# A change to a kernel

A Trainium2 kernel in raw Bass. Each change is traced through the code before it is run; then its result is given, and at the end why.

## The inputs

From the reference program:

~~~python
kernel_name = 'mk_sandwich_d1_jaxref_r8_cf1b76'
~~~

The reference program's inputs, by name, type and shape:

~~~text
L0_attn_x: float32 [16, 256, 256]
L0_attn_W_Q: float32 [16, 256, 128]
L0_attn_W_K: float32 [16, 256, 128]
L0_attn_W_V: float32 [16, 256, 128]
L0_attn_W_O: float32 [16, 128, 256]
L0_attn_b_Q: float32 [16, 128]
L0_attn_b_K: float32 [16, 128]
L0_attn_b_V: float32 [16, 128]
L0_attn_b_O: float32 [256]
L0_ffn_gate_W_packed: int32 [2048, 128]
L0_ffn_gate_scales: float32 [2048, 8]
L0_ffn_up_W_packed: int32 [2048, 128]
L0_ffn_up_scales: float32 [2048, 8]
L0_ffn_down_W_packed: int32 [256, 1024]
L0_ffn_down_scales: float32 [256, 64]
~~~

## The kernel

This version passes the check below. Parts that the changes do not touch are left out, as marked.

~~~python
import concourse.bass as bass
from concourse import mybir
from contextlib import ExitStack
F32 = mybir.dt.float32
F32R = mybir.dt.float32r
I32 = mybir.dt.int32
F16 = mybir.dt.float16
ALU = mybir.AluOpType
ACT = mybir.ActivationFunctionType
P = 128
D = 256
KT = D // P
HEADS = 16
E = 128
SEQ = 256
CHUNK = 512
TT = CHUNK // P
TOKENS = 16 * SEQ
NCH = TOKENS // CHUNK
HG = 4
EPS = 1e-5
MASKED = -100000.0 * float(E) ** 0.5
SCALE = float(E) ** -0.5
# ... lines 24 to 29 stand in the diff
    def __init__(self, sem, value=0):
        self.sem, self.value = sem, value
    def add(self, ins, by=1):
# ... lines 33 to 39 stand in the diff
        def sem(name):
            return ctx.enter_context(nc.semaphore(name))
        wq_p = [sb(f"wq_{s}", [P, HEADS, KT, E], F32R) for s in ("hi", "lo")]
# ... lines 43 to 49 stand in the diff
        bias_v = sb("bias_v", [P, HEADS])
        bias_o = sb("bias_o", [P, D])
        mask = sb("mask", [P, SEQ])
        ident = sb("ident", [P, P])
        power = sb("power", [P, TT])
        x_in = sb("x_in", [P, TT, D])
        x_res = sb("x_res", [P, TT, D])
        xn = sb("xn", [P, TT, D])
        xnT = [sb(f"xnT_{s}", [P, KT, CHUNK], F32R) for s in ("hi", "lo")]
# ... lines 59 to 67 stand in the diff
        stats = sb("stats", [P, TT, 6])
        mv = sb("mv", [P, TT, 2])
        var_eps = sb("var_eps", [P, TT])
        rstd = sb("rstd", [P, TT])
        token = sb("token", [P, 2])
        FB, UB = 3, 3
        fbank = [ctx.enter_context(nc.psum_tensor(f"fbank{i}", [P, 512], F32)) for i in range(FB)]
        ubank = [ctx.enter_context(nc.psum_tensor(f"ubank{i}", [P, 512], F32)) for i in range(UB)]
        obank = [ctx.enter_context(nc.psum_tensor(f"obank{i}", [P, 2, D], F32)) for i in range(2)]
# ... lines 77 to 82 stand in the diff
        s_res_used = sem("residual_added")
        s_stored = sem("x1_stored")
        s_var = sem("variance_ready")
        s_rstd = sem("rstd_ready")
        s_pool = sem("pool_chain")
        s_xn = sem("xn_ready")
# ... lines 89 to 98 left out
        s_out = sem("out_ready")
        s_out_used = sem("out_evacuated")
# ... lines 101 to 116 stand in the diff
        FULL0 = KT + 2
        def step_plan(j):
            plan = [("q", j + 1), ("k", j + 1)]
            if j == HEADS - 2:
                plan += [("xT", kt) for kt in range(KT)]
            plan += [("pT", j)]
            if j % HG == 0:
# ... lines 124 to 132 left out
        for j, what in order:
            if what[0] in FULLS:
                group = j // HG if what[0] == "v" else 0
                place[what + (group,)] = len(place)
        assert len(place) == FPC
        def full_index(kind, n, group=0):
            return place[(kind, n, group)]
        block = ctx.enter_context(nc.Block())
# ... lines 141 to 175 stand in the diff
                if bias is None:
                    return act.activation(dst, bank, ACT.Copy)
                return act.activation(dst, bank, ACT.Identity, bias=bias)
            def full(n, dst, bank, bias=None):
                act.wait_ge(s_full, n + 1)
# ... lines 181 to 187 stand in the diff
                               scale=-1.0, accum_out=sums[i][b][:, 1:2]).then_inc(s_exp, 1)
            for kt in range(KT):
                full(kt, xnT[0][:, kt, :], fbank[kt % FB][:])
            act.wait_ge(s_bias, 64)
            full(KT, qT[0][0][:], fbank[KT % FB][:], bias_q[:, 0:1])
# ... lines 193 to 201 stand in the diff
                        n = c * FPC + (FULL0 + i)
                        h = m % HEADS
                        if kind == "q":
                            full(n, qT[h % 2][0][:], bank, bias_q[:, h:h + 1])
                        elif kind == "k":
                            full(n, kT[h % 2][0][:], bank, bias_k[:, h:h + 1])
                        elif kind == "v":
                            full(n, v[0][:, m, :], bank)
                        elif kind == "z":
# ... lines 211 to 213 left out
                    elif kind == "pT":
                        for b in range(2):
# ... lines 216 to 224 stand in the diff
                nc.tensor.matmul(out, a[0], b[0], start=start, stop=False, skip_group_check=skip)
                nc.tensor.matmul(out, a[0], b[1], start=False, stop=False, skip_group_check=skip)
                return nc.tensor.matmul(out, a[1], b[0], start=False, stop=stop,
                                        skip_group_check=skip)
# ... lines 229 to 241 left out
            def scores(i, b, bank):
                q, k = qT[i], kT[i]
                o = b * SEQ
                three(bank[:, 0:P], [p[:, o:o + P] for p in q], [p[:, o:o + P] for p in k],
                      True, True)
                three(bank[:, P:384], [p[:, o + P:o + SEQ] for p in q],
                      [p[:, o:o + SEQ] for p in k], True, True).then_inc(s_scores, 1)
            pe.wait_ge(s_const, 3)
            pe.wait_ge(s_xn, 1)
# ... lines 251 to 257 stand in the diff
                    bank_free(n)
                for kt in range(KT):
                    last = three(fbank[n % FB][:], [p[:, 0, kt, :] for p in w],
                                 [p[:, kt, :] for p in xnT], kt == 0, kt == KT - 1)
# ... lines 262 to 265 left out
            with pe.Fori(0, NCH) as c:
                base = c * FPC
                for j, what in order:
                    kind, m = what
                    if kind in FULLS:
                        i = full_index(kind, m, j // HG if kind == "v" else 0)
                        bank = fbank[(FULL0 + i) % FB]
                        n = base + (FULL0 + i)
# ... lines 274 to 280 stand in the diff
                    elif kind == "xT":
                        bank_free(n)
                        if m == 0:
                            pe.wait_ge(s_xn, c + 2)
# ... lines 285 to 291 stand in the diff
                                         [p[:, kt, m * P:(m + 1) * P] for p in xnT],
                                         [p[:, j:j + HG, kt, :] for p in wv_p],
                                         kt == 0, kt == KT - 1)
                        last.then_inc(s_full, 1)
                    elif kind == "scores":
                        pe.wait_ge(s_lo, base + (FULL0 + full_index("k", m) + 1))
                        for b in range(2):
                            u = 2 * m + b
                            if m == HEADS:
                                pe.wait_ge(s_pT_lo, c * UPC + (UPC - 1 + b))
                            elif u >= UB:
                                pe.wait_ge(s_pT_lo, c * UPC + (u - UB + 1))
                            scores(h % 2, b, ubank[(u % UPC) % UB])
                    elif kind == "pT":
# ... lines 306 to 312 stand in the diff
                            nc.tensor.transpose(bank[:, 2 * P:384], pr[:, 2 * P:384],
                                                ident[:]).then_inc(s_pT, 1)
                    elif kind == "z":
                        bank_free(n)
                        if m % HG == 0:
                            pe.wait_ge(s_lo, base + (FULL0 + full_index("v", TT - 1, m // HG) + 1))
                        e0 = (m % HG) * E
                        for b in range(2):
                            pe.wait_ge(s_pT_lo, c * UPC + (2 * m + b + 1))
                            o = b * SEQ
                            three(bank[:, o:o + SEQ], [p[:, 2 * b, e0:e0 + E] for p in v],
                                  [p[:, 0:SEQ] for p in pT[b]], True, False)
                            last = three(bank[:, o + P:o + SEQ],
                                         [p[:, 2 * b + 1, e0:e0 + E] for p in v],
                                         [p[:, SEQ:384] for p in pT[b]], False, True)
                        last.then_inc(s_full, 1)
                    elif kind == "out":
# ... lines 330 to 336 stand in the diff
                                         [p[:, m, :] for p in wo_p],
                                         m == 0 and t % 2 == 0, m == HEADS - 1, skip=True)
                        if m == HEADS - 1:
                            last.then_inc(s_out, 1)
        @block.vector
        def _(dve):
            chain = Tally(s_dve)
            def after(ins, loop=None):
                chain.add(ins)
                dve.wait_ge(s_dve, chain.value if loop is None else loop + chain.value)
            def full(n, dst, hi, bank, bias=None):
                dve.wait_ge(s_hi, n + 1)
                if bias is None:
                    ins = dve.tensor_tensor(dst, bank, hi.bitcast(F32), ALU.subtract)
                else:
                    ins = dve.scalar_tensor_tensor(dst, bank, bias, hi.bitcast(F32),
                                                   ALU.add, ALU.subtract)
                ins.then_inc(s_lo, 1)
            def mask_scores(u, i, b, bank):
                dve.wait_ge(s_scores, u + 1)
# ... lines 357 to 363 stand in the diff
            def normalise(u, i, b, loop):
# ... lines 365 to 371 stand in the diff
                for i in (t, t + 1):
                    last = dve.bn_stats(stats[:, i, :], src[:, i, :])
                after(last, loop)
# ... lines 375 to 384 left out
            def finish_x1(part, c, loop):
# ... lines 386 to 392 left out
                elif part == 4:
                    dve.wait_ge(s_xres, c * 16 + 16)
                    dve.tensor_tensor(xn[:], xn[:], x_res[:], ALU.add).then_inc(s_res_used, 1)
            def norm_next_x(part, c, loop):
                if part in (0, 1):
                    dve.wait_ge(s_x, c * 16 + 32)
                    stats_of(x_in, 2 * part, loop)
                    if part == 1:
                        moments()
                elif part in (2, 3):
                    dve.wait_ge(s_rstd, c * 2 + 3)
                    dve.wait_ge(s_stored, c * 16 + 16)
# ... lines 405 to 410 stand in the diff
                stats_of(x_in, t, None)
            moments()
            dve.wait_ge(s_rstd, 1)
            for t in (0, 2):
                last = standardise(xn, x_in, t)
            last.then_inc(s_xn, 1)
            for kt in range(KT):
                full(kt, xnT[1][:, kt, :], xnT[0][:, kt, :], fbank[kt % FB][:])
            dve.wait_ge(s_bias, 64)
            full(KT, qT[0][1][:], qT[0][0][:], fbank[KT % FB][:], bias_q[:, 0:1])
            full(KT + 1, kT[0][1][:], kT[0][0][:], fbank[(KT + 1) % FB][:], bias_k[:, 0:1])
            dve.wait_ge(s_const, 3)
            for b in range(2):
# ... lines 424 to 430 stand in the diff
                loop = c * per_step
                for j, what in order:
                    kind, m = what
                    h = m % HEADS
                    if kind in FULLS:
                        i = full_index(kind, m, j // HG if kind == "v" else 0)
# ... lines 437 to 442 left out
                        elif kind == "v":
                            full(n, v[1][:, m, :], v[0][:, m, :], bank)
                        elif kind == "z":
                            full(n, zT[1][:], zT[0][:], bank, bias_v[:, h:h + 1])
                            if j < 5:
# ... lines 448 to 453 stand in the diff
                        for b in range(2):
                            u = 2 * m + b
                            dve.wait_ge(s_pT_hi, c * UPC + (u + 1))
                            dve.tensor_tensor(pT[b][1][:], ubank[u % UB][:, 0:384],
                                              pT[b][0][:].bitcast(F32),
                                              ALU.subtract).then_inc(s_pT_lo, 1)
# ... lines 460 to 476 left out
        def _(pool):
# ... lines 478 to 481 left out
            pool.affine_select(out=ident[:], in_=ident[:], compare_op=ALU.not_equal, fill=1.0,
                               base=0, pattern=[[-1, P]], channel_multiplier=1).then_inc(s_const, 1)
# ... lines 484 to 487 left out
            chain = Tally(s_pool, 2)
            def roots(count, loop):
                pool.wait_ge(s_var, count)
                pool.sem_inc(s_pool_held, 1)
                chain.add(pool.tensor_scalar(var_eps[:], mv[:, :, 1], EPS, 1.0, ALU.add, ALU.mult))
# ... lines 493 to 533 stand in the diff
        x_res = sb("x1_res", [P, TT, D])
        xn = sb("x1n", [P, TT, D])
        y = sb("y", [P, TT, D])
        xnT = [sb(f"x1nT_{s}", [P, KT, CHUNK], F32R) for s in ("hi", "lo")]
        sq = [sb(f"sq{i}", [P, CHUNK]) for i in range(2)]
        th = [sb(f"th{i}", [P, CHUNK]) for i in range(2)]
        act_v = [sb(f"inter{i}", [P, CHUNK]) for i in range(2)]
        iT = [[sb(f"iT{i}_{s}", [P, CHUNK], F32R) for s in ("hi", "lo")] for i in range(4)]
        stats = sb("stats2", [P, TT, 6])
        mv = sb("mv2", [P, TT, 2])
        var_eps = sb("var_eps2", [P, TT])
        rstd = sb("rstd2", [P, TT])
        token = sb("token2", [P, 2])
# ... lines 547 to 561 stand in the diff
        s_rstd = sem("rstd2_ready")
        s_xn = sem("x1n_ready")
# ... lines 564 to 572 left out
        s_iT_lo = sem("inter_lo")
        s_down = sem("down_ready")
# ... lines 575 to 591 stand in the diff
            if j == NT - 2:
                return [("xT", 0), ("down", j), ("gu", j + 2)]
            return [("gu", j + 2), ("down", j)]
        order = [(j, what) for j in range(NT) for what in plan(j)]
        block = ctx.enter_context(nc.Block())
# ... lines 597 to 610 stand in the diff
                if c is NCH - 1:
                    sp.dma_start(x_in[:], x1_v[:, 0:TT, :]).then_inc(s_x, 16)
                else:
                    sp.dma_start(x_in[:], x1_v[:, bass.ds((c + 1) * TT, TT), :]).then_inc(s_x, 16)
            def finish(c):
                sp.wait_ge(s_y, c + 1)
                sp.dma_start(out_v[:, bass.ds((c - 1) * TT, TT), :], y[:]).then_inc(s_stored, 16)
            def residual(c):
                sp.dma_start(x_res[:], x1_v[:, bass.ds(c * TT, TT), :]).then_inc(s_xres, 16)
            look_ahead(0)
            sp.wait_ge(s_y, 1)
# ... lines 622 to 630 left out
            sp.wait_ge(s_stored, 16 + NCH * 16)
        @block.scalar
        def _(act):
            def x_hi(kt, count):
                act.wait_ge(s_xT, count)
                act.activation(xnT[0][:, kt, :], (gbank, hbank)[kt][2][:],
                               ACT.Copy).then_inc(s_xT_hi, 1)
            def square(n, j):
                act.wait_ge(s_gu, n + 1)
                act.activation(sq[j % 2][:], gbank[slot(j)][:], ACT.Square).then_inc(s_sq, 1)
            def tanh(n, j):
                act.wait_ge(s_arg, n + 1)
                act.activation(th[j % 2][:], th[j % 2][:], ACT.Tanh,
                               scale=GELU_C * GELU_A).then_inc(s_tanh, 1)
# ... lines 645 to 655 stand in the diff
            tanh(0, 0)
            square(1, 1)
            inter_hi(0, 0)
            tanh(1, 1)
            with act.Fori(0, NCH) as c:
                base = c * NT
# ... lines 662 to 669 left out
                act.wait_ge(s_stored, c * 16 + 16)
# ... lines 671 to 675 left out
        def _(pe):
            def three(out, a, b, start, stop, skip=False):
                nc.tensor.matmul(out, a[0], b[0], start=start, stop=False, skip_group_check=skip)
                nc.tensor.matmul(out, a[0], b[1], start=False, stop=False, skip_group_check=skip)
                return nc.tensor.matmul(out, a[1], b[0], start=False, stop=stop,
                                        skip_group_check=skip)
            def transpose_x(count):
                pe.wait_ge(s_xn, count)
                for kt in range(KT):
                    bank = (gbank, hbank)[kt][2]
                    for t in range(TT):
                        last = nc.tensor.transpose(bank[:, t * P:(t + 1) * P],
                                                   xn[:, t, kt:D:KT], ident[:])
# ... lines 689 to 703 stand in the diff
                base = c * NT
                for j, (kind, m) in order:
                    if kind == "xT":
                        pe.wait_ge(s_inter, base + (m + NT - 1))
                        transpose_x(c + 2)
                    elif kind == "gu":
                        if m == NT:
                            pe.wait_ge(s_xT_lo, c * KT + 2 * KT)
                            pe.wait_ge(s_inter, base + NT)
                        elif 3 <= m < NT:
                            pe.wait_ge(s_inter, base + (m - 2))
                        gate_up(m)
                    else:
                        pe.wait_ge(s_iT_hi, base + (m + 1))
                        pe.wait_ge(s_iT_lo, base + (m + 1))
# ... lines 719 to 727 stand in the diff
        @block.vector
        def _(dve):
            chain = Tally(s_dve)
            def after(ins, loop=None):
                chain.add(ins)
                dve.wait_ge(s_dve, chain.value if loop is None else loop + chain.value)
# ... lines 734 to 747 left out
            def finish_y(part, c, loop):
# ... lines 749 to 756 left out
                else:
                    t = 2 * (part - 4)
                    dve.wait_ge(s_xres, c * 16 + 16)
# ... lines 760 to 763 left out
            def norm_next_x(part, c, loop):
                if part in (0, 1):
                    dve.wait_ge(s_x, c * 16 + 32)
# ... lines 767 to 769 left out
                elif part in (2, 3):
                    dve.wait_ge(s_rstd, c * 2 + 3)
                    last = standardise(xn, x_in, 2 * (part - 2))
                    if part == 3:
                        last.then_inc(s_xn, 1)
            def x_lo(kt, count):
                dve.wait_ge(s_xT_hi, count)
                dve.tensor_tensor(xnT[1][:, kt, :], (gbank, hbank)[kt][2][:],
                                  xnT[0][:, kt, :].bitcast(F32), ALU.subtract).then_inc(s_xT_lo, 1)
            def argument(n, j):
                dve.wait_ge(s_sq, n + 1)
                dve.scalar_tensor_tensor(th[j % 2][:], sq[j % 2][:], 1.0 / GELU_A,
                                         gbank[slot(j)][:], ALU.add, ALU.mult).then_inc(s_arg, 1)
            def gated(n, j, loop):
                dve.wait_ge(s_tanh, n + 1)
                after(dve.scalar_tensor_tensor(act_v[j % 2][:], th[j % 2][:], 1.0,
                                               gbank[slot(j)][:], ALU.add, ALU.mult), loop)
# ... lines 787 to 814 stand in the diff
            dve.wait_ge(s_rstd, 1)
            for t in (0, 2):
                last = standardise(xn, x_in, t)
            last.then_inc(s_xn, 1)
            for kt in range(KT):
                x_lo(kt, kt + 1)
# ... lines 821 to 823 left out
            per_step = NT + 6
            start = chain.value
            with dve.Fori(0, NCH) as c:
                base = c * NT
                loop = c * per_step
                for j, (kind, m) in order:
# ... lines 830 to 832 left out
                    elif kind == "gu":
                        if m >= 2:
                            argument(base + m, m)
                            dve.wait_ge(s_iT_lo, base + (m - 1))
# ... lines 837 to 845 left out
        def _(pool):
            pool.memset(power[:], -0.5).then_inc(s_pool, 1)
            pool.memset(ident[:], 0.0).then_inc(s_const, 1)
            pool.memset(token[:, 1:2], 0.0).then_inc(s_stored, 16)
            pool.wait_ge(s_const, 1)
            pool.affine_select(out=ident[:], in_=ident[:], compare_op=ALU.not_equal, fill=1.0,
                               base=0, pattern=[[-1, P]], channel_multiplier=1).then_inc(s_const, 1)
            chain = Tally(s_pool, 1)
            def roots(count, loop):
                pool.wait_ge(s_var, count)
                pool.sem_inc(s_pool_held, 1)
                chain.add(pool.tensor_scalar(var_eps[:], mv[:, :, 1], EPS, 1.0, ALU.add, ALU.mult))
                pool.wait_ge(s_pool, chain.value if loop is None else loop + chain.value)
                pool.tensor_tensor(rstd[:], var_eps[:], power[:], ALU.pow).then_inc(s_rstd, 1)
            def inter_lo(n, j):
# ... lines 861 to 872 stand in the diff
                base = c * NT
                for j, (kind, m) in order:
                    if kind == "gu":
                        inter_lo(base + (m - 1), m - 1)
                        if j == 1:
                            roots(c * 2 + 2, c * 2)
# ... lines 879 to 919 stand in the diff
~~~

## The check

Each version is built for the chip and then run in the instruction-level simulator with its race detector on. The run must end, and the outputs must be finite and agree with the reference within bounds. A version can fail by a data race, a semaphore race, a deadlock, NaN or inf, wrong values, a read of memory that it has not written, or a refusal by the build. The simulator fills memory that was never written with NaN and refuses most reads of bytes that still belong to an earlier tile.

## Change 1, to the kernel above

~~~diff
--- before.py
+++ after.py
@@ -24,6 +24,8 @@
 MLP = 2048
 NT = MLP // P
 BLK = 32
+PIECES = 3 * NT
+PPS = PIECES // NCH
 GELU_C = 0.7978845608028654
 GELU_A = 0.044715
 class Tally:
@@ -33,7 +35,11 @@
         ins.then_inc(self.sem, by)
         self.value += by
         return self.value
-def attention_phase(nc, x_v, wq, wk, wv, wo, bq, bk, bv, bo, x1_v):
+PAIRS = [pair for h in range(0, HEADS, HG) for pair in (
+    (("q", h), ("k", h)), (("v", h), ("v", h + 1)), (("v", h + 2), ("v", h + 3)),
+    (("q", h + 1), ("k", h + 1)), (("o", h), ("o", h + 1)), (("q", h + 2), ("k", h + 2)),
+    (("q", h + 3), ("k", h + 3)), (("o", h + 2), ("o", h + 3)))]
+def attention_phase(nc, x_v, w_pairs, bq, bk, bv, bo, words_v, scales_v, x1_v, w4_v):
     with ExitStack() as ctx:
         def sb(name, shape, dt=F32):
             return ctx.enter_context(nc.sbuf_tensor(name, shape, dt))
@@ -43,7 +49,7 @@
         wk_p = [sb(f"wk_{s}", [P, HEADS, KT, E], F32R) for s in ("hi", "lo")]
         wv_p = [sb(f"wv_{s}", [P, HEADS, KT, E], F32R) for s in ("hi", "lo")]
         wo_p = [sb(f"wo_{s}", [P, HEADS, D], F32R) for s in ("hi", "lo")]
-        RAW = 3
+        RAW = 2
         raw = sb("w_raw", [P, RAW, 2, D])
         bias_q = sb("bias_q", [P, HEADS])
         bias_k = sb("bias_k", [P, HEADS])
@@ -59,9 +65,14 @@
         qT = [[sb(f"qT{i}_{s}", [P, CHUNK], F32R) for s in ("hi", "lo")] for i in range(2)]
         kT = [[sb(f"kT{i}_{s}", [P, CHUNK], F32R) for s in ("hi", "lo")] for i in range(2)]
         v = [sb(f"v_{s}", [P, TT, HG * E], F32R) for s in ("hi", "lo")]
-        probs = [[sb(f"probs{i}{b}", [P, 384]) for b in range(2)] for i in range(2)]
+        probs = [sb(f"probs{b}", [P, 384]) for b in range(2)]
         pT = [[sb(f"pT{b}_{s}", [P, 384], F32R) for s in ("hi", "lo")] for b in range(2)]
         zT = [sb(f"zT_{s}", [P, CHUNK], F32R) for s in ("hi", "lo")]
+        words = sb("words", [P, P], I32)
+        spread = sb("spread", [P, P], I32)
+        scale = sb("scale", [P, P])
+        w4 = sb("w4", [P, 2, P])
+        w4_p = [[sb(f"w4_{i}{s}", [P, 2, P], F32R) for s in ("hi", "lo")] for i in range(2)]
         nmax = [[sb(f"nmax{i}{b}", [P, 2]) for b in range(2)] for i in range(2)]
         sums = [[sb(f"sums{i}{b}", [P, 2]) for b in range(2)] for i in range(2)]
         rsum = [sb(f"rsum{b}", [P, 2]) for b in range(2)]
@@ -77,6 +88,11 @@
         s_w = [sem(f"w_loaded{i}") for i in range(RAW)]
         s_w_split = sem("w_split")
         s_bias = sem("bias_loaded")
+        s_words = sem("words_loaded")
+        s_w4 = sem("w4_dequantised")
+        s_w4_hi = sem("w4_hi")
+        s_w4_lo = sem("w4_lo")
+        s_w4_stored = sem("w4_stored")
         s_const = sem("const_ready")
         s_x = sem("x_loaded")
         s_xres = sem("x_res_loaded")
@@ -101,16 +117,11 @@
         s_dve_held = sem("dve_held")
         s_pool_held = sem("pool_held")
         s_dve = sem("dve_chain")
-        pairs = []
-        for h in range(0, HEADS, HG):
-            pairs += [((wq, wq_p, h), (wk, wk_p, h)), ((wv, wv_p, h), (wv, wv_p, h + 1)),
-                      ((wv, wv_p, h + 2), (wv, wv_p, h + 3)),
-                      ((wq, wq_p, h + 1), (wk, wk_p, h + 1)), ((wo, wo_p, h), (wo, wo_p, h + 1)),
-                      ((wq, wq_p, h + 2), (wk, wk_p, h + 2)),
-                      ((wq, wq_p, h + 3), (wk, wk_p, h + 3)),
-                      ((wo, wo_p, h + 2), (wo, wo_p, h + 3))]
-        def split_count(w, h):
-            return 1 + [any(m[0] is w and m[2] == h for m in pair) for pair in pairs].index(True)
+        parts_of = {"q": wq_p, "k": wk_p, "v": wv_p, "o": wo_p}
+        def split_count(kind, h):
+            return 1 + [(kind, h) in pair for pair in PAIRS].index(True)
+        W4_SLOTS = [5, 6, 7, 11, 12, 13]
+        assert len(W4_SLOTS) == PPS
         FPC = 2 * HEADS + HEADS + (HEADS // HG) * TT + KT
         assert FPC % FB == 0
         UPC = 2 * HEADS
@@ -141,35 +152,15 @@
         @block.sync
         def _(sp):
             sp.dma_start(x_in[:], x_v[:, 0:TT, :]).then_inc(s_x, 16)
-            for n, pair in enumerate(pairs):
+            for n in range(len(PAIRS)):
                 if n >= RAW:
                     sp.wait_ge(s_w_split, n - RAW + 1)
-                for i, (w, _, h) in enumerate(pair):
-                    if w is wo:
-                        dst, src = raw[:, n % RAW, i, :], w[h, :, :]
-                    else:
-                        dst = raw[:, n % RAW, i, :].rearrange("p (k e) -> p k e", k=KT)
-                        src = w[h, :, :].rearrange("(k p) e -> p k e", p=P)
-                    sp.dma_start(dst, src).then_inc(s_w[n % RAW], 16)
+                sp.dma_start(raw[:, n % RAW], w_pairs[n]).then_inc(s_w[n % RAW], 16)
                 if n == RAW - 1:
-                    sp.dma_start(bias_o[:], bo.partition_broadcast(P)).then_inc(s_bias, 16)
                     for dst, src in ((bias_q, bq), (bias_k, bk), (bias_v, bv)):
                         sp.dma_start(dst[:], src[:, :]).then_inc(s_bias, 16)
-            sp.dma_start(x_res[:], x_v[:, 0:TT, :]).then_inc(s_xres, 16)
-            def finish(c):
-                sp.wait_ge(s_res_used, c + 1)
-                sp.dma_start(x1_v[:, bass.ds(c * TT, TT), :], xn[:]).then_inc(s_stored, 16)
-            with sp.Fori(0, NCH - 1) as c:
-                sp.wait_ge(s_xn, c + 1)
-                sp.dma_start(x_in[:], x_v[:, bass.ds((c + 1) * TT, TT), :]).then_inc(s_x, 16)
-                finish(c)
-                sp.dma_start(x_res[:], x_v[:, bass.ds(c * TT, TT), :]).then_inc(s_xres, 16)
-            sp.wait_ge(s_xn, NCH)
-            sp.dma_start(x_in[:], x_v[:, 0:TT, :]).then_inc(s_x, 16)
-            finish(NCH - 1)
-            sp.dma_start(x_res[:], x_v[:, bass.ds((NCH - 1) * TT, TT), :]).then_inc(s_xres, 16)
-            finish(NCH)
-            sp.wait_ge(s_stored, (NCH + 1) * 16)
+                    sp.dma_start(bias_o[:], bo.partition_broadcast(P)).then_inc(s_bias, 16)
+                    sp.dma_start(x_res[:], x_v[:, 0:TT, :]).then_inc(s_xres, 16)
         @block.scalar
         def _(act):
             def split_hi(dst, bank, bias=None):
@@ -181,7 +172,7 @@
                 split_hi(dst, bank, bias).then_inc(s_hi, 1)
             def exps(u, i, b):
                 act.wait_ge(s_masked, u + 1)
-                pr = probs[i][b]
+                pr = probs[b]
                 act.activation(pr[:, 0:P], pr[:, 0:P], ACT.Exp, bias=nmax[i][b][:, 0:1],
                                scale=-1.0, accum_out=sums[i][b][:, 0:1])
                 act.activation(pr[:, P:384], pr[:, P:384], ACT.Exp, bias=nmax[i][b][:, 1:2],
@@ -193,9 +184,33 @@
             full(KT + 1, kT[0][0][:], fbank[(KT + 1) % FB][:], bias_k[:, 0:1])
             for b in range(2):
                 exps(b, 0, b)
+            def finish(c):
+                act.wait_ge(s_res_used, c + 1)
+                act.dma_start(x1_v[:, bass.ds(c * TT, TT), :], xn[:]).then_inc(s_stored, 16)
+            def w4_store(n, k):
+                act.wait_ge(s_w4_lo, n + 2)
+                for part in range(2):
+                    act.dma_start(w4_v[part][:, bass.ds(n, 1)],
+                                  w4_p[k % 2][part][:].bitcast(F32).unsqueeze(1)).then_inc(s_w4_stored, 16)
+            def w4_hi(n, k):
+                act.wait_ge(s_w4, n + 1)
+                act.wait_ge(s_w4_stored, n * 32 + 32)
+                act.activation(w4_p[k % 2][0][:], w4[:], ACT.Copy).then_inc(s_w4_hi, 1)
+            def w4_load(n):
+                act.dma_start(words[:], words_v[:, bass.ds(n * P, P)]).then_inc(s_words, 16)
+                act.dma_start(scale[:], scales_v[:, bass.ds(n * P, P)].unsqueeze(1).broadcast_to(
+                    [P // 16, 16, P])).then_inc(s_words, 16)
             with act.Fori(0, NCH) as c:
                 for j, what in order:
                     kind, m = what
+                    if kind == "q" and j == 0:
+                        act.wait_ge(s_xn, c + 1)
+                        act.dma_start(x_in[:],
+                                      x_v[:, bass.ds((c + 1) * TT, TT), :]).then_inc(s_x, 16)
+                    if kind == "q" and j == 6:
+                        finish(c)
+                        act.dma_start(x_res[:],
+                                      x_v[:, bass.ds(c * TT, TT), :]).then_inc(s_xres, 16)
                     if kind in FULLS:
                         i = full_index(kind, m, j // HG if kind == "v" else 0)
                         bank = fbank[(FULL0 + i) % FB][:]
@@ -216,9 +231,21 @@
                             u = 2 * m + b
                             act.wait_ge(s_pT, c * UPC + (u + 1))
                             split_hi(pT[b][0][:], ubank[u % UB][:, 0:384]).then_inc(s_pT_hi, 1)
+                        for k, at in enumerate(W4_SLOTS):
+                            if j == at + 2:
+                                w4_store(c * PPS + k, k)
+                        for k, at in enumerate(W4_SLOTS):
+                            if j == at + 1:
+                                w4_hi(c * PPS + k, k)
+                        for k, at in enumerate(W4_SLOTS):
+                            if j == at:
+                                w4_load(c * PPS + k)
                     elif kind == "scores":
                         for b in range(2):
                             exps(c * UPC + (2 * m + b), m % 2, b)
+            finish(NCH)
+            act.wait_ge(s_stored, (NCH + 1) * 16)
+            act.wait_ge(s_w4_stored, (PIECES + 2 - 1) * 32)
         @block.tensor
         def _(pe):
             def three(out, a, b, start, stop, skip=False):
@@ -251,7 +278,7 @@
             for kt in range(KT):
                 transpose_x(kt, kt, fbank[kt % FB])
             pe.wait_ge(s_lo, KT)
-            pe.wait_ge(s_w_split, split_count(wk, 0))
+            pe.wait_ge(s_w_split, split_count("k", 0))
             for m, w in ((0, wq_p), (1, wk_p)):
                 n = KT + m
                 if n >= FB:
@@ -274,7 +301,7 @@
                     h = m % HEADS
                     if kind in ("q", "k"):
                         if kind == "q" and m < HEADS:
-                            pe.wait_ge(s_w_split, split_count(wk, m))
+                            pe.wait_ge(s_w_split, split_count("k", m))
                         if kind == "q" and m == HEADS:
                             pe.wait_ge(s_lo, base + (FULL0 + full_index("xT", KT - 1) + 1))
                         project(n, bank[:], wq_p if kind == "q" else wk_p, h, False)
@@ -285,7 +312,7 @@
                         transpose_x(n, m, bank)
                     elif kind == "v":
                         if m == 0:
-                            pe.wait_ge(s_w_split, split_count(wv, j + HG - 1))
+                            pe.wait_ge(s_w_split, split_count("v", j + HG - 1))
                         bank_free(n)
                         for kt in range(KT):
                             last = three(bank[:].rearrange("p (h e) -> p h e", h=HG),
@@ -306,7 +333,7 @@
                         for b in range(2):
                             u = 2 * m + b
                             bank = ubank[u % UB]
-                            pr = probs[m % 2][b]
+                            pr = probs[b]
                             pe.wait_ge(s_probs, c * UPC + (u + 1))
                             nc.tensor.transpose(bank[:, 0:P], pr[:, 0:P], ident[:])
                             nc.tensor.transpose(bank[:, P:2 * P], pr[:, P:2 * P], ident[:])
@@ -330,7 +357,7 @@
                         pe.wait_ge(s_lo, base + (FULL0 + full_index("z", m) + 1))
                         if m == 0:
                             pe.wait_ge(s_out_used, c + 1)
-                        pe.wait_ge(s_w_split, split_count(wo, m))
+                        pe.wait_ge(s_w_split, split_count("o", m))
                         for t in range(TT):
                             last = three(obank[t // 2][:, t % 2, :],
                                          [p[:, t * P:(t + 1) * P] for p in zT],
@@ -357,7 +384,7 @@
                 dve.sem_inc(s_dve_held, 1)
                 for lo, hi, part in ((0, P, 0), (P, 384, 1)):
                     last = dve.tensor_tensor_reduce(
-                        out=probs[i][b][:, lo:hi], in0=bank[:, lo:hi],
+                        out=probs[b][:, lo:hi], in0=bank[:, lo:hi],
                         in1=mask[:, SEQ - (hi - lo):SEQ], scale=-SCALE, scalar=3.0e38,
                         op0=ALU.add, op1=ALU.min, accum_out=nmax[i][b][:, part:part + 1])
                 last.then_inc(s_masked, 1)
@@ -365,7 +392,7 @@
                 dve.wait_ge(s_exp, u + 1)
                 after(dve.reciprocal(rsum[b][:], sums[i][b][:]), loop)
                 for lo, hi, part in ((0, P, 0), (P, 384, 1)):
-                    last = dve.tensor_scalar_mul(probs[i][b][:, lo:hi], probs[i][b][:, lo:hi],
+                    last = dve.tensor_scalar_mul(probs[b][:, lo:hi], probs[b][:, lo:hi],
                                                  rsum[b][:, part:part + 1])
                 last.then_inc(s_probs, 1)
             def stats_of(src, t, loop):
@@ -405,6 +432,23 @@
                     last = standardise(xn, x_in, 2 * (part - 2))
                     if part == 3:
                         last.then_inc(s_xn, 1)
+            def dequantise(n, loop):
+                dve.wait_ge(s_words, n * 32 + 32)
+                after(dve.tensor_scalar(spread[:], words[:], 0xF0, 12, ALU.bitwise_and,
+                                        ALU.logical_shift_left), loop)
+                after(dve.scalar_tensor_tensor(spread[:], words[:], 0xF, spread[:],
+                                               ALU.bitwise_and, ALU.bitwise_or), loop)
+                dve.tensor_scalar(words[:], spread[:], 0x80008, 12, ALU.bitwise_and,
+                                  ALU.logical_shift_left)
+                after(dve.tensor_scalar(spread[:], spread[:], 0x70007, 9, ALU.bitwise_and,
+                                        ALU.logical_shift_left), loop)
+                after(dve.tensor_tensor(spread[:], spread[:], words[:], ALU.bitwise_or), loop)
+                dve.wait_ge(s_w4_lo, n + 1)
+                pair = spread[:].bitcast(F16).rearrange("p (w r) -> p r w", r=2)
+                for r in range(2):
+                    last = dve.scalar_tensor_tensor(w4[:, r, :], pair[:, r, :], 16384.0,
+                                                    scale[:], ALU.mult, ALU.mult)
+                last.then_inc(s_w4, 1)
             dve.memset(token[:, 0:1], 0.0).then_inc(s_out_used, 1)
             dve.wait_ge(s_x, 16)
             for t in (0, 2):
@@ -424,7 +468,7 @@
                 mask_scores(b, 0, b, ubank[b])
             for b in range(2):
                 normalise(b, 0, b, None)
-            per_step = 2 * HEADS + 6
+            per_step = 2 * HEADS + 6 + 4 * PPS
             start = chain.value
             with dve.Fori(0, NCH) as c:
                 base = c * FPC
@@ -448,6 +492,9 @@
                                 finish_x1(j, c, loop)
                             elif 8 <= j < 12:
                                 norm_next_x(j - 8, c, loop)
+                            for k, at in enumerate(W4_SLOTS):
+                                if j == at:
+                                    dequantise(c * PPS + k, loop)
                         else:
                             full(n, xnT[1][:, m, :], xnT[0][:, m, :], bank)
                     elif kind == "pT":
@@ -493,41 +540,52 @@
                 pool.wait_ge(s_pool, chain.value if loop is None else loop + chain.value)
                 pool.tensor_tensor(rstd[:], var_eps[:], power[:], ALU.pow).then_inc(s_rstd, 1)
             roots(1, None)
-            for n, pair in enumerate(pairs):
-                pool.wait_ge(s_w[n % RAW], 32 * (n // RAW + 1))
+            def w4_lo(n, k):
+                pool.wait_ge(s_w4_hi, n + 1)
+                pool.tensor_tensor(w4_p[k % 2][1][:], w4[:], w4_p[k % 2][0][:].bitcast(F32),
+                                   ALU.subtract).then_inc(s_w4_lo, 1)
+            pool.memset(token[:, 0:1], 0.0).then_inc(s_w4_lo, 1)
+            pool.memset(token[:, 1:2], 0.0).then_inc(s_w4_stored, 32)
+            for n, pair in enumerate(PAIRS):
+                pool.wait_ge(s_w[n % RAW], 16 * (n // RAW + 1))
                 views = []
-                for i, (w, parts, h) in enumerate(pair):
+                for i, (kind, h) in enumerate(pair):
                     src = raw[:, n % RAW, i, :]
-                    if w is not wo:
+                    if kind != "o":
                         src = src.rearrange("p (k e) -> p k e", k=KT)
-                    views.append((src, parts[0][:, h], parts[1][:, h]))
+                    views.append((src, parts_of[kind][0][:, h], parts_of[kind][1][:, h]))
                 for src, hi, lo in views:
                     chain.add(pool.tensor_copy(hi, src))
                 pool.wait_ge(s_pool, chain.value)
                 for src, hi, lo in views:
                     last = pool.tensor_tensor(lo, src, hi.bitcast(F32), ALU.subtract)
                 last.then_inc(s_w_split, 1)
-            with pool.Fori(0, NCH) as c:
-                roots(c * 2 + 2, c * 2)
-                roots(c * 2 + 3, c * 2)
-            roots(NCH * 2 + 2, NCH * 2 - 2)
-def mlp_phase(nc, x1_v, packed, scales, out_v):
+                if n == len(PAIRS) // 4 - 1:
+                    roots(2, None)
+                elif n == len(PAIRS) // 2 - 1:
+                    w4_lo(0, 0)
+                elif n == 3 * len(PAIRS) // 4 - 1:
+                    w4_lo(1, 1)
+                    w4_lo(2, 2)
+                    roots(3, None)
+            for k in range(3, PPS):
+                w4_lo(k, k)
+            base = chain.value - 2
+            with pool.Fori(1, NCH) as c:
+                roots(c * 2 + 2, c * 2 + (base - chain.value))
+                for k in range(3):
+                    w4_lo(c * PPS + k, k)
+                roots(c * 2 + 3, c * 2 + (base - chain.value + 1))
+                for k in range(3, PPS):
+                    w4_lo(c * PPS + k, k)
+            roots(NCH * 2 + 2, None)
+def mlp_phase(nc, x1_v, w4_v, out_v):
     with ExitStack() as ctx:
         def sb(name, shape, dt=F32):
             return ctx.enter_context(nc.sbuf_tensor(name, shape, dt))
         def sem(name):
             return ctx.enter_context(nc.semaphore(name))
-        wg_p = [sb(f"wg_{s}", [P, KT, MLP], F32R) for s in ("hi", "lo")]
-        wu_p = [sb(f"wu_{s}", [P, KT, MLP], F32R) for s in ("hi", "lo")]
-        wd_p = [sb(f"wd_{s}", [P, NT, D], F32R) for s in ("hi", "lo")]
-        WORDS = MLP * D // 2 // P
-        PW = 512
-        words = [sb(f"words{i}", [P, PW], I32) for i in range(3)]
-        scale = [sb(f"scale{i}", [P, PW]) for i in range(3)]
-        spread = sb("spread", [P, PW], I32)
-        signs = sb("signs", [P, PW], I32)
-        codes = sb("codes", [P, PW], I32)
-        wfull = [sb(f"wfull{i}", [P, 2, PW]) for i in range(2)]
+        w4 = [sb(f"w4all_{s}", [P, PIECES, 2, P], F32R) for s in ("hi", "lo")]
         ident = sb("ident2", [P, P])
         power = sb("power2", [P, TT])
         x_in = sb("x1_in", [P, TT, D])
@@ -547,15 +605,12 @@
         gbank = [ctx.enter_context(nc.psum_tensor(f"gbank{i}", [P, 512], F32)) for i in range(3)]
         hbank = [ctx.enter_context(nc.psum_tensor(f"hbank{i}", [P, 512], F32)) for i in range(3)]
         obank = [ctx.enter_context(nc.psum_tensor(f"dbank{i}", [P, 2, D], F32)) for i in range(2)]
-        s_words = [sem(f"words_loaded{i}") for i in range(3)]
+        s_w4 = [sem(f"w4_loaded{q}") for q in range(NT // 2)]
         s_const = sem("const2_ready")
         s_pool = sem("pool2_chain")
         s_dve = sem("dve2_chain")
         s_dve_held = sem("dve2_held")
         s_pool_held = sem("pool2_held")
-        s_wfull = sem("weights_dequantised")
-        s_w_hi = sem("weights_hi")
-        s_w_lo = sem("weights_lo")
         s_x = sem("x1_loaded")
         s_xres = sem("x1_res_loaded")
         s_var = sem("variance2_ready")
@@ -575,17 +630,6 @@
         s_down_used = sem("down_evacuated")
         s_y = sem("y_ready")
         s_stored = sem("out_stored")
-        pieces = [(m, i) for i in range(WORDS // PW) for m in range(3)]
-        def parts(n):
-            m, i = pieces[n]
-            if m < 2:
-                return [[p[:, r, i * PW:(i + 1) * PW] for p in (wg_p, wu_p)[m]]
-                        for r in range(2)]
-            pairs = PW // D
-            return [[p[:, 2 * pairs * i + r:2 * pairs * (i + 1):2, :] for p in wd_p]
-                    for r in range(2)]
-        def like(src, dst):
-            return src if len(dst.shape) == 2 else src.rearrange("p (t h) -> p t h", h=D)
         def slot(j):
             return (j % NT) % 3
         def plan(j):
@@ -597,14 +641,10 @@
         @block.sync
         def _(sp):
             sp.dma_start(x_in[:], x1_v[:, 0:TT, :]).then_inc(s_x, 16)
-            for n, (m, i) in enumerate(pieces):
-                if n >= 3:
-                    sp.wait_ge(s_wfull, n - 2)
-                sp.dma_start(words[n % 3][:],
-                             packed[m][:, i * PW:(i + 1) * PW]).then_inc(s_words[n % 3], 16)
-                sp.dma_start(scale[n % 3][:],
-                             scales[m][:, i * PW:(i + 1) * PW].unsqueeze(1).broadcast_to(
-                                 [P // 16, 16, PW])).then_inc(s_words[n % 3], 16)
+            for q in range(NT // 2):
+                for part in range(2):
+                    sp.dma_start(w4[part][:, q * 6:q * 6 + 6].bitcast(F32), w4_v[part][:, q * 6:q * 6 + 6]
+                                 ).then_inc(s_w4[q], 16)
             sp.dma_start(x_res[:], x1_v[:, 0:TT, :]).then_inc(s_xres, 16)
             def look_ahead(c):
                 sp.wait_ge(s_xn, c + 1)
@@ -645,11 +685,6 @@
             def inter_hi(n, j):
                 act.wait_ge(s_inter, n + 1)
                 act.activation(iT[j % 4][0][:], act_v[j % 2][:], ACT.Copy).then_inc(s_iT_hi, 1)
-            for n in range(len(pieces)):
-                act.wait_ge(s_wfull, n + 1)
-                for r, dst in enumerate(parts(n)):
-                    last = act.activation(dst[0], like(wfull[n % 2][:, r, :], dst[0]), ACT.Copy)
-                last.then_inc(s_w_hi, 1)
             for kt in range(KT):
                 x_hi(kt, kt + 1)
             square(0, 0)
@@ -689,15 +724,17 @@
                     last.then_inc(s_xT, 1)
             def gate_up(j):
                 i = j % NT
-                for w, banks in ((wg_p, gbank), (wu_p, hbank)):
+                if i % 2 == 0:
+                    pe.wait_ge(s_w4[i // 2], 32)
+                for up, banks in ((0, gbank), (1, hbank)):
                     for kt in range(KT):
-                        last = three(banks[slot(j)][:], [p[:, kt, i * P:(i + 1) * P] for p in w],
+                        n = 6 * (i // 2) + 2 * (i % 2) + up
+                        last = three(banks[slot(j)][:], [p[:, n, kt, :] for p in w4],
                                      [p[:, kt, :] for p in xnT], kt == 0, kt == KT - 1)
                 last.then_inc(s_gu, 1)
             pe.wait_ge(s_const, 2)
             transpose_x(1)
             pe.wait_ge(s_xT_lo, KT)
-            pe.wait_ge(s_w_lo, len(pieces))
             gate_up(0)
             gate_up(1)
             with pe.Fori(0, NCH) as c:
@@ -719,9 +756,10 @@
                         if m == 0:
                             pe.wait_ge(s_down_used, c + 1)
                         for t in range(TT):
-                            last = three(obank[t // 2][:, t % 2, :],
-                                         [p[:, t * P:(t + 1) * P] for p in iT[m % 4]],
-                                         [p[:, m, :] for p in wd_p],
+                            out = obank[t // 2][:, t % 2, :].rearrange("p (h e) -> p h e", e=P)
+                            n = 6 * (m // 2) + 4
+                            last = three(out, [p[:, t * P:(t + 1) * P] for p in iT[m % 4]],
+                                         [p[:, n:n + 2, m % 2, :] for p in w4],
                                          m == 0 and t % 2 == 0, m == NT - 1, skip=True)
                         if m == NT - 1:
                             last.then_inc(s_down, 1)
@@ -787,28 +825,6 @@
                 dve.scalar_tensor_tensor(act_v[j % 2][:], act_v[j % 2][:], 0.5,
                                          hbank[slot(j)][:], ALU.mult, ALU.mult).then_inc(s_inter, 1)
             dve.memset(y[:], 0.0).then_inc(s_down_used, 1)
-            def dequantise(n):
-                w = words[n % 3][:]
-                dve.wait_ge(s_words[n % 3], 32 * (n // 3 + 1))
-                if n >= 2:
-                    dve.wait_ge(s_w_lo, n - 1)
-                after(dve.tensor_scalar(spread[:], w, 0xF0, 12, ALU.bitwise_and,
-                                        ALU.logical_shift_left))
-                after(dve.scalar_tensor_tensor(spread[:], w, 0xF, spread[:], ALU.bitwise_and,
-                                               ALU.bitwise_or))
-                dve.tensor_scalar(signs[:], spread[:], 0x80008, 12, ALU.bitwise_and,
-                                  ALU.logical_shift_left)
-                after(dve.tensor_scalar(codes[:], spread[:], 0x70007, 9, ALU.bitwise_and,
-                                        ALU.logical_shift_left))
-                after(dve.tensor_tensor(codes[:], codes[:], signs[:], ALU.bitwise_or))
-                pair = codes[:].bitcast(F16).rearrange("p (w r) -> p r w", r=2)
-                for r in range(2):
-                    last = dve.scalar_tensor_tensor(wfull[n % 2][:, r, :], pair[:, r, :], 16384.0,
-                                                    scale[n % 3][:], ALU.mult, ALU.mult)
-                last.then_inc(s_wfull, 1)
-            for n in range(len(pieces)):
-                dequantise(n)
-            dve.wait_ge(s_x, 16)
             for t in (0, 2):
                 stats_of(x_in, t, None)
             moments()
@@ -861,12 +877,6 @@
                 pool.wait_ge(s_iT_hi, n + 1)
                 pool.tensor_tensor(iT[j % 4][1][:], act_v[j % 2][:], iT[j % 4][0][:].bitcast(F32),
                                    ALU.subtract).then_inc(s_iT_lo, 1)
-            for n in range(len(pieces)):
-                pool.wait_ge(s_w_hi, n + 1)
-                for r, dst in enumerate(parts(n)):
-                    last = pool.tensor_tensor(dst[1], like(wfull[n % 2][:, r, :], dst[1]),
-                                              dst[0].bitcast(F32), ALU.subtract)
-                last.then_inc(s_w_lo, 1)
             roots(1, None)
             inter_lo(0, 0)
             with pool.Fori(0, NCH) as c:
@@ -879,41 +889,48 @@
                         elif j == 8:
                             roots(c * 2 + 3, c * 2)
             roots(NCH * 2 + 2, NCH * 2 - 2)
-def block_kernel(nc, x, wq, wk, wv, wo, bq, bk, bv, bo, packed, scales, out):
+def block_kernel(nc, x, w_pairs, bq, bk, bv, bo, words, scales, out):
     x_v = x.rearrange("b (t p) d -> p (b t) d", p=P)
     out_v = out.rearrange("b (t p) d -> p (b t) d", p=P)
     x1 = nc.dram_tensor("x1_scratch", (TOKENS + CHUNK, D), F32, kind="Internal").ap()
     x1_v = x1.rearrange("(t p) d -> p t d", p=P)
-    attention_phase(nc, x_v, wq, wk, wv, wo, bq, bk, bv, bo, x1_v)
-    mlp_phase(nc, x1_v[:, TT:, :], packed, scales, out_v)
-_INS = ["L0_attn_x", "L0_attn_W_Q", "L0_attn_W_K", "L0_attn_W_V", "L0_attn_W_O",
-        "L0_attn_b_Q", "L0_attn_b_K", "L0_attn_b_V", "L0_attn_b_O",
-        "L0_ffn_gate_W_packed", "L0_ffn_gate_scales", "L0_ffn_up_W_packed", "L0_ffn_up_scales",
-        "L0_ffn_down_W_packed", "L0_ffn_down_scales"]
+    w4_v = [nc.dram_tensor(f"w4_{s}_scratch", (P, PIECES, 2, P), F32, kind="Internal").ap()
+            for s in ("hi", "lo")]
+    attention_phase(nc, x_v, w_pairs, bq, bk, bv, bo, words, scales, x1_v, w4_v)
+    mlp_phase(nc, x1_v[:, TT:, :], w4_v, out_v)
 def kernel(**inputs):
     import numpy as _np
     import concourse.bacc as _bacc
     from concourse import mybir as _mybir
     from concourse.bass_utils import run_bass_kernel_spmd as _run
     nc = _bacc.Bacc("TRN2", target_bir_lowering=False, num_devices=1)
-    laid = {name: _np.asarray(inputs[name]) for name in _INS}
-    for name in ("L0_attn_b_Q", "L0_attn_b_K", "L0_attn_b_V"):
-        laid[name] = laid[name].T
-    tiles = _np.arange(MLP).reshape(MLP // (2 * P), P, 2).transpose(0, 2, 1).reshape(MLP)
-    for name in ("L0_ffn_gate_W_packed", "L0_ffn_gate_scales",
-                 "L0_ffn_up_W_packed", "L0_ffn_up_scales"):
-        laid[name] = laid[name][tiles].T
-    for name in ("L0_ffn_down_W_packed", "L0_ffn_down_scales"):
-        w = laid[name]
-        groups = MLP // (2 * P)
-        laid[name] = w.reshape(D, groups, -1).transpose(2, 1, 0).reshape(-1, groups * D)
+    given = {name.removeprefix("L0_"): _np.asarray(a) for name, a in inputs.items()}
+    heads = {kind: given[f"attn_W_{kind.upper()}"] for kind in "qkvo"}
+    for kind in "qkv":
+        heads[kind] = heads[kind].reshape(HEADS, KT, P, E).transpose(0, 2, 1, 3)
+    pairs = _np.stack([_np.stack([heads[kind][h].reshape(P, D) for kind, h in pair], axis=1)
+                       for pair in PAIRS])
+    q = NT // 2
+    def columns(kind):
+        gate, up = (given[f"ffn_{m}_{kind}"].reshape(q, P, 2, -1).transpose(3, 0, 2, 1)
+                    for m in ("gate", "up"))
+        down = given[f"ffn_down_{kind}"].reshape(2, P, q, -1).transpose(3, 2, 0, 1)
+        gate_up = _np.stack([gate, up], axis=3).reshape(gate.shape[0], q, 4, P)
+        return _np.concatenate([gate_up, down], axis=2).reshape(gate.shape[0], PIECES * P)
+    laid = {
+        "x": _np.concatenate([given["attn_x"], given["attn_x"][:CHUNK // SEQ]]),
+        "w_pairs": pairs,
+        "b_Q": given["attn_b_Q"].T, "b_K": given["attn_b_K"].T, "b_V": given["attn_b_V"].T,
+        "b_O": given["attn_b_O"],
+        "words": columns("W_packed"), "scales": columns("scales"),
+    }
     arrays, aps = {}, []
-    for name in _INS:
-        a = _np.ascontiguousarray(laid[name])
+    for name, a in laid.items():
+        a = _np.ascontiguousarray(a)
         arrays[f"in_{name}"] = a
         aps.append(nc.dram_tensor(f"in_{name}", a.shape, _mybir.dt.from_np(a.dtype),
                                   kind="ExternalInput").ap())
     out = nc.dram_tensor("out_0", (16, SEQ, D), _mybir.dt.float32, kind="ExternalOutput").ap()
-    block_kernel(nc, *aps[:9], [aps[9], aps[11], aps[13]], [aps[10], aps[12], aps[14]], out)
+    block_kernel(nc, *aps, out)
     r = _run(nc, [arrays], core_ids=[0])
     return r.results[0]["out_0"]
~~~

### Trace

1. The diff in order.
- Constants: PIECES = 48, PPS = 6.
- PAIRS replaces `pairs`: 4 groups of 8, so 32 pairs. `w_pairs` is one host-packed tensor. RAW goes from 3 to 2.
- `probs` goes from [i][b] to [b]. New SBUF: words, spread, scale, w4, w4_p. New semaphores: s_words, s_w4, s_w4_hi, s_w4_lo, s_w4_stored.
- SP loses the chunk loop. ACT gains `finish`, the x_in and x_res loads, and w4_load, w4_hi, w4_store.
- DVE gains `dequantise`; per_step grows by 4*PPS.
- Pool gains w4_lo, interleaved with the weight splits and `roots`; its loop becomes Fori(1, NCH), with new chain offsets.
- MLP: weights come from DRAM scratch into `w4`; the dequantise, split and hi loops go, together with some waits; PE indexes `w4`.
- Host: x is padded by one chunk, and words and scales are put into columns.

2. Attention SBUF in bytes per partition. Weights 131072, raw 4096, biases 1216, mask 1024, ident 512, x_in/x_res/xn 12288, xnT 8192, qT 8192, kT 8192, v 16384, probs 3072, pT 6144, zT 4096, words/spread/scale 1536, w4 1024, w4_p 4096, smalls about 264. The sum is about 211400. The Trainium skill's SBUF page gives about 208 KiB usable, 212992. It fits, even if the small tensors are padded to 32 bytes. In the MLP, w4 takes 98304, equal to the three pairs it replaces, and scratch is removed.

3. Does single-buffered `probs` let head m overwrite scores of head m-1 that are not yet transposed? For b = 1 the PE scores step waits `s_pT_lo` for u-2 = 2m-1 units, which includes head m-1, b = 0. So pT(m-1) must precede scores(m) on PE. The tensor-engine page says matmuls complete in program order, so `s_scores` covers those transposes. Closed.

4. Weight load. `w_pairs[n]` is [P, 2, D], one DMA of 16, and Pool waits `16 * (n // RAW + 1)`. SP waits `s_w_split` n-1 before reusing a slot. The bias total is 4 DMAs, 64. These counts agree.

5. x movement on ACT. Iteration c waits `s_xn` c+1 and loads chunk c+1; c = 7 reads tiles 32 to 35, which the padding supplies (36 tiles). `finish(c)` at j = 6 needs s_res_used from part 4 at j = 4. The x_res load follows that same wait, so its last reader is done. finish(NCH) and s_stored = 144 end the phase. No cycle is found.

6. The w4 pipeline. n = 0: load at j = 5, dequantise at z j = 5, hi at j = 6, store at j = 7. hi(1) at j = 7 waits s_w4_stored >= 64, which is the initial 32 plus store 0. store(n) waits s_w4_lo n+2, the initial 1 plus lo 0..n. load(n+1) follows hi(n), which waited s_w4 n+1, so words and scale are free. Last: 32 + 48*32 = 49*32, the final wait. Closed.

7. Pool interleave for c = 0. After pair 7, heads 0 to 3 are ready; s_var 2 comes from an early finish part (some of its lines are left out), while q4 is first needed at j = 3. After pair 15, w4_lo(0) needs j = 6, which uses head 7 (pair 14). After pair 23, lo(1), lo(2) and roots(3) need up to j = 9, head 10 (pair 21). No deadlock follows.

8. Is the new `token[:, 0:1]` memset on Pool unordered with the DVE memset of the same bytes? DVE's memset precedes the work that raises s_var, and Pool's comes after `roots(1, None)`, which waits s_var. Ordered.

9. `dequantise` has 4 calls of `after`, so per_step + 24 is right. The spread rewrite in place follows a reader of spread on the same engine; the vector page says the next operation does not start until the pipe empties.

10. Pool chain with V the value before the loop. First roots: loop = 2c-2, wait V+1+2c-2; at c = 1 that is V+1, at c = 2 it is V+3. Second: V+2 at c = 1. Both are right. After the loop the Python tally is V+2, but seven iterations have raised s_pool to V+14. `roots(NCH * 2 + 2, None)` adds one and waits `s_pool` >= V+3, which is already met. The `tensor_tensor(rstd[:], var_eps[:], ...)` that follows therefore reads var_eps with no effective wait on the `tensor_scalar` that writes it. The removed form passed NCH*2-2, which kept the count. The GPSIMD page's explicit warning concerns partitions of another core, and these are the same partitions, so this is a probable race rather than a certain one.

11. Host layout in the MLP. Gate row 256q + 2p + par goes to column (q, 2*par + up, p). PE uses n = 6*(i//2) + 2*(i%2) + up, with nibble r = kt; xnT uses `kt:D:KT`, so contraction index 2p + kt agrees. Down uses pieces 4 and 5 as the output halves and nibble m%2. Scales: 8 rows spread over 16 partitions each. Values agree.

12. MLP loads: six pieces per q, two DMAs into s_w4[q], and PE waits 32 for even i. Inside the chunk loop the count remains met. Closed.

13. Which waits left with the removed MLP blocks? PE's `s_w_lo` is replaced by s_w4[q]. On DVE the hunk also removes `dve.wait_ge(s_x, 16)`. What remains is `dve.memset(y[:], 0.0).then_inc(s_down_used, 1)`, then `for t in (0, 2): stats_of(x_in, t, None)`. SP's first MLP instruction is `sp.dma_start(x_in[:], x1_v[:, 0:TT, :]).then_inc(s_x, 16)`. Does something else order them? The attention phase keeps `dve.wait_ge(s_x, 16)` before its `stats_of`, whose body is plain bn_stats. The MLP body of `stats_of` is in left-out lines, but norm_next_x waits `s_x` itself before its own statistics, so the helper holds no such wait on the printed evidence. The first `x_lo` and rstd waits come later.

14. So bn_stats reads x_in while the DMA, on other queues, may still be writing it. The DMA page says only the full semaphore count means that the data has landed, and puts the fixed DMA cost near 2 us; the only DVE work before the read is the memset of y. That conflict stands on every schedule, because no wait on s_x lies between the two.

15. Forecast: the unordered x_in read against its load in the MLP is the firm fault, with the spent s_pool wait on var_eps at the end of attention as an earlier probable one. Both are data races. Stale bytes could also surface as wrong values or as an invalid read, but the race detector should name the conflict first.

Verdict before the run: it fails with a data race (chance of passing: 4 in 100).

### Result

The version failed with a data race.

~~~text
RaceCondition: Single-core race (core 0)
READ(var_eps) without proper synchronization with prior op WRITE(var_eps) which is Pool instruction #223, but this READ is only synchronized with Pool instructions through #222.
Prior Instruction I-3614 :  PL TensorScalarPtr out=[dt.float32@var_eps_set:[[4, 128], [1, 4]]] in=[dt.float32@mv_set+1:[[8, 128], [2, 4]], 0.00001, 1] op0=AluOpType.add reverse0=False op1=AluOpType.mult reverse1=False apply_transpose=False is_tensor_scalar_addr=False is_scalar_tensor_tensor=False is_tensor_tensor_scan=False negate_second_output=False  update:S[pool_chain]++1
Current Instruction I-3616 :  PL TensorTensor wait:S[pool_chain]>=72 out=[dt.float32@rstd_set:[[4, 128], [1, 4]]] in=[dt.float32@var_eps_set:[[4, 128], [1, 4]], dt.float32@power_set:[[4, 128], [1, 4]]] op=AluOpType.pow  update:S[rstd_ready]++1
~~~

## Trying a fix

Step 10 found this: the wait of 72 on `pool_chain` is the stale tally, while the `var_eps` write makes the count 84. The final `roots` needs offset 12, `NCH * 2 - 4`. Steps 13 and 14 found the removed `s_x` wait, which is restored too.

~~~diff
--- before.py
+++ after.py
@@ -579,5 +579,5 @@
                 for k in range(3, PPS):
                     w4_lo(c * PPS + k, k)
-            roots(NCH * 2 + 2, None)
+            roots(NCH * 2 + 2, NCH * 2 - 4)
 def mlp_phase(nc, x1_v, w4_v, out_v):
     with ExitStack() as ctx:
@@ -826,4 +826,5 @@
                                          hbank[slot(j)][:], ALU.mult, ALU.mult).then_inc(s_inter, 1)
             dve.memset(y[:], 0.0).then_inc(s_down_used, 1)
+            dve.wait_ge(s_x, 16)
             for t in (0, 2):
                 stats_of(x_in, t, None)
~~~

The tally before the loop is 69; seven iterations add 14, and the last write brings `s_pool` to 84, which 72 + 12 now demands exactly, so the wait neither passes early nor hangs. The restored `s_x` wait is met by the first load of the MLP phase. The remaining risk is a further fault in the MLP phase, in its new weight loads or indices, that the first race kept from showing. Chance of passing: 87 in 100.

The patched version passed the check.

The pass confirms that the offset 12 orders the `var_eps` read and that no further fault shows under the check; the version was not run on a chip. The patch cures the race: the wait equals the count that the write itself reaches, and no overlap or part of the change is given up. The restored `s_x` wait was not tested alone, so the run does not prove that hunk.

## Why change 1 failed

The deciding rule is the checker's, shown by the message: Pool's program order does not order this read after the write. Before the change the last call passed `NCH * 2 - 2`, and its wait for 70 + 14 = 84 was exact.

For the `s_x` wait the rule is the DMA page's: only the full count says that the load has landed. The line before `stats_of` gave this before the change.

On a chip the case is unclear. Both operands cover the same partitions, and the Trainium skill's GPSIMD page warns of partitions that a different core wrote.

The trace in hindsight. Step 10 decided it: it found the spent wait and the stale offset. It reached the real pair but ranked it second.

Step 10's "a probable race rather than a certain one" is false for the checker: no wait covers the write on any schedule, and the run reported it. Step 15's "earlier probable one" repeats that error; its "firm fault" is a second fault that the runs do not contradict.

Step 9's "does not start until the pipe empties" omits the vector page's limit that an operation not held starts earlier.

That second fault, the missing `dve.wait_ge(s_x, 16)` of steps 13 and 14, was not run alone. Step 13 inferred the left-out `stats_of` body, and step 7 partly rested on left-out lines.

To carry over. When a semaphore tally is built while tracing a hardware loop once, add the increments of the other trips to each wait after the loop whose count comes from that tally, and recheck this wherever the loop's bounds or offsets change.
